# A change to a kernel

A Trainium2 kernel in raw Bass. Each change is traced through the code before it is run; then its result is given, and at the end why.

## The inputs

From the reference program:

~~~python
kernel_name = 'mk_macaron_d1_jaxref_r8_a2d548'
~~~

The reference program's inputs, by name, type and shape:

~~~text
L0_attn_x: float32 [16, 256, 128]
L0_attn_ln_w: float32 [128]
L0_attn_ln_b: float32 [128]
L0_attn_wq: float32 [16, 128, 8]
L0_attn_wk: float32 [16, 128, 8]
L0_attn_wv: float32 [16, 128, 8]
L0_attn_wo: float32 [128, 128]
L0_ffn_ln1_weight: float32 [128]
L0_ffn_ln1_bias: float32 [128]
L0_ffn_ln2_weight: float32 [128]
L0_ffn_ln2_bias: float32 [128]
L0_ffn_qkv_weight: float32 [256, 128]
L0_ffn_proj_weight: float32 [128, 128]
L0_ffn_router_weight: float32 [128, 8]
L0_ffn_moe_w1: float32 [8, 128, 512]
L0_ffn_moe_w2: float32 [8, 512, 128]
~~~

## The kernel

This version passes the check below. Parts that the changes do not touch are left out, as marked.

~~~python
from contextlib import ExitStack
import numpy as np
import concourse.bass as bass
from concourse import mybir
F32 = mybir.dt.float32
BF16 = mybir.dt.bfloat16
U32 = mybir.dt.uint32
I32 = mybir.dt.int32
ALU = mybir.AluOpType
ACT = mybir.ActivationFunctionType
AX = mybir.AxisListType
P = 128
EPS = 1e-5
HEADS, HD = 16, 8
SCALE = HD ** -0.5
NEG = -1e30
CREDIT = 32
def done(n):
    return n + (1 + CREDIT)
class Chain:
    def __init__(self, engine, sem):
        self.engine, self.sem, self.n = engine, sem, 0
    def __call__(self, ins):
        self.n += 1
        ins.then_inc(self.sem, 1)
        self.engine.wait_ge(self.sem, self.n)
def ahead_of(engine, count, ahead, rest):
    ahead(0, 0)
    with engine.Fori(0, count // 2 - 1) as i:
        for u in range(2):
            ahead(i * 2 + (u + 1), 1 - u)
            rest(i * 2 + u, u)
    ahead(count - 1, 1)
    rest(count - 2, 0)
    rest(count - 1, 1)
def bcast(ap, axis, n):
    wide = ap.unsqueeze(axis)
    shape = list(wide.shape)
    shape[axis] = n
    return wide.broadcast_to(shape)
def macaron_kernel(nc, x, at_ln_w, at_ln_b, wq, wk, wv, wo, ln1_w, ln1_b, ln2_w, ln2_b,
                   qkv_w, proj_w, router_w, moe_w1, moe_w2, out, stages=3):
    S, B, D = x.shape
    NT = S * B // P
    HALVES = B // P
    E, _, FF = moe_w1.shape
    FC = FF // P
    CAP = -(-S * B * 2 * 5 // (4 * E))
    CH = 2 * P
    NCH = CAP // CH
# ... lines 51 to 53 left out
    ROW = D + 4
    TOKEN, FIRST = D, D + 1
    N = S * B
    queues = [nc.dram_tensor(f"queue{i}", [E * CAP, ROW], F32).ap() for i in range(2)]
    answers = nc.dram_tensor("answers", [2 * N, D], F32).ap()
    q_parts = nc.dram_tensor("q_parts", [S, 3, D, B], BF16).ap()
    k_parts = nc.dram_tensor("k_parts", [S, 3, D, B], BF16).ap()
    zero_rows = nc.dram_tensor("zero_rows", [3, HEADS * B], BF16).ap()
    ctx = ExitStack()
    with ctx:
        def sb(name, shape, dt=F32):
            return ctx.enter_context(nc.sbuf_tensor(name, shape, dt))
        taken = []
        def sem(name):
            taken.append(nc.alloc_semaphore(name))
            return taken[-1]
        def recycle_semaphores():
            nc.clear_and_free_semaphores(taken)
            taken.clear()
            nc.all_engine_barrier()
        banks = [ctx.enter_context(nc.psum_tensor(f"bank{i}", [P, 512], F32)) for i in range(2)]
        st_ps = [ctx.enter_context(nc.psum_tensor(f"pair{i}", [P, 2, 512], F32)) for i in range(2)]
        banks += [ctx.enter_context(nc.psum_tensor(f"bank{i}", [P, 512], F32)) for i in (2, 3)]
        X = sb("X", [P, NT, D])
# ... lines 78 to 80 left out
        V = sb("V", [P, NT, D])
# ... lines 82 to 90 left out
        before = sb("before", [P, P])
# ... lines 92 to 106 left out
        filled = nc.alloc_semaphore("filled")
# ... lines 108 to 174 left out
            def _(pe):
                pe.wait_ge(loads, 16 * 14)
                pe.wait_ge(consts, 4)
                for i in range(2):
                    pe.transpose(banks[0][:, i * P:(i + 1) * P], qkv_in[i], ident[:, :])
                pe.transpose(banks[0][:, 2 * P:3 * P], proj_in, ident[:, :]).then_inc(wt_ps, 1)
# ... lines 181 to 195 left out
        def inverse_sqrt(chain, y, ve, t):
            dve = chain.engine
            chain(dve.tensor_scalar(y.bitcast(I32), ve.bitcast(I32), -0.5, float(0x5F3759DF), ALU.mult, ALU.add))
            for _ in range(3):
                chain(dve.scalar_tensor_tensor(t, y, -0.5, y, ALU.mult, ALU.mult))
                chain(dve.tensor_tensor(t, t, ve, ALU.mult))
                chain(dve.scalar_tensor_tensor(y, t, 1.5, y, ALU.add, ALU.mult))
        def norm_factors(chain, a, b, double):
            dve = chain.engine
            var, ve, t = (x_[:, a:b] for x_ in tiny[0:3])
            me, mo = stats[:, a:b, 1], stats[:, a:b, 4]
            chain(dve.tensor_tensor(t, me, mo, ALU.subtract))
            chain(dve.scalar_tensor_tensor(t, t, 0.25, t, ALU.mult, ALU.mult))
            chain(dve.tensor_tensor(var, stats[:, a:b, 2], stats[:, a:b, 5], ALU.add))
            chain(dve.scalar_tensor_tensor(var, var, 1.0 / D, t, ALU.mult, ALU.add))
            chain(dve.tensor_tensor(t, me, mo, ALU.add))
            chain(dve.tensor_scalar(mean[:, a:b], t, 0.5, None, ALU.mult))
            chain(dve.tensor_scalar(ve, var, EPS, None, ALU.add))
            inverse_sqrt(chain, r0[:, a:b], ve, t)
            if double:
                chain(dve.tensor_tensor(var, var, r0[:, a:b], ALU.mult))
                chain(dve.tensor_tensor(var, var, r0[:, a:b], ALU.mult))
                chain(dve.tensor_scalar(ve, var, EPS, None, ALU.add))
                inverse_sqrt(chain, r01[:, a:b], ve, t)
                chain(dve.tensor_tensor(r01[:, a:b], r01[:, a:b], r0[:, a:b], ALU.mult))
        def input_norm(dve, own):
            norm_factors(Chain(dve, own), 0, NT, True)
        sc = [sb(f"sc{i}", [P, HALVES, S, HEADS]) for i in range(4)]
        reduced = [sb(f"reduced{i}", [P, 512]) for i in range(2)]
        attnT = [sb(f"attnT{i}", [P, B]) for i in range(2)]
        mx = sb("mx", [P, HALVES, HEADS])
        den = sb("den", [P, HALVES, HEADS])
        logits = sb("logits", [P, NT, E])
        picks = [sb(f"pick{i}", [P, NT, E]) for i in range(2)]
        ranks = sb("ranks", [P, NT, E])
        tops = [sb(f"top{i}", [P, NT]) for i in range(2)]
        second = sb("second", [P, NT])
        gaps = sb("gaps", [P, NT])
        place = [sb(f"place{i}", [P, NT]) for i in range(2)]
        work = [sb(f"work{i}", [P, NT, E]) for i in range(2)]
        gate = [sb(f"gate{i}", [P, NT]) for i in range(2)]
        put_at = [sb(f"put_at{i}", [P, NT], U32) for i in range(2)]
        picked = sb("picked", [P, NT, E], BF16)
        picked_before = sb("picked_before", [P, E], BF16)
        answer_at = [sb(f"answer_at{i}", [P, 2], U32) for i in range(NCH)]
        choice = [sb(f"choice{i}", [P, 2]) for i in range(2)]
        w1s = [prodQ[0][:, 2 * i:2 * i + 2, :].rearrange("p a b -> p (a b)") for i in range(2)]
        w2s = [prodQ[0][:, 4 + 2 * i:6 + 2 * i, :].rearrange("p a (c f) -> p (a c) f", f=D) for i in range(2)]
        hidden = [prodQ[1][:, 4 * i:4 * i + 4, :] for i in range(2)]
        xe = [prodQ[1][:, 8 + 2 * i:10 + 2 * i, :].rearrange("p a b -> p (a b)")[:, 0:2 * ROW]
              .rearrange("p (a f) -> p a f", a=2) for i in range(2)]
        xeT = [prodQ[1][:, 12 + i, :] for i in range(2)]
        ye = [prodQ[1][:, 14 + i, :] for i in range(2)]
        def ffn_half(half, last):
            L = f"f{half}"
            def sm(name):
                return sem(f"{L}_{name}")
            queue = queues[half]
            G = NT // 4
            z_ready, zT_ps, zT_ready, qk_ps, q_copied, k_copied, v_ps, v_copied = credited = [
                sm(n) for n in ("z_ready", "zT_ps", "zT_ready", "qk_ps", "q_copied", "k_copied", "v_ps", "v_copied")]
            ln_own, coef = sm("ln_own"), sm("coef")
            shift = tiny[1]
            pz = [banks[0], banks[1]]
            pqk, pv = st_ps, [banks[2], banks[3]]
            with nc.Block() as block:
                @block.sync
                def _(sp):
                    for c in credited:
                        sp.sem_inc(c, CREDIT)
                @block.vector
                def _(dve):
                    def normalise(n, u):
                        dve.wait_ge(zT_ps, done(n - 2))
                        for k in range(4):
                            j = n * 4 + k
                            ins = dve.tensor_scalar(stageZ[u][:, k, :], X[:, bass.ds(j, 1), :],
                                                    mean[:, bass.ds(j, 1)], r01[:, bass.ds(j, 1)],
                                                    ALU.subtract, ALU.mult)
                        ins.then_inc(z_ready, 1)
                    def keep_k(n, u):
                        dve.wait_ge(qk_ps, done(n))
                        dve.tensor_copy(kT[:, bass.ds(n * 2, 2), :],
                                        pqk[u][:, 1, :].rearrange("p (s b) -> p s b", s=2)).then_inc(k_copied, 1)
                    input_norm(dve, ln_own)
                    dve.scalar_tensor_tensor(shift[:, :], mean[:, :], -1.0, r0[:, :], ALU.mult, ALU.mult)\
                       .then_inc(coef, 1)
                    ahead_of(dve, G, normalise, keep_k)
                @block.tensor
                def _(pe):
                    def turn(n, u):
                        pe.wait_ge(z_ready, done(n))
                        pe.wait_ge(zT_ready, done(n - 2))
                        for k in range(4):
                            ins = pe.transpose(pz[u][:, k * P:(k + 1) * P], stageZ[u][:, k, :], ident[:, :])
                        ins.then_inc(zT_ps, 1)
                    def project(n, u):
                        pe.wait_ge(zT_ready, done(n))
                        pe.wait_ge(q_copied, done(n - 2))
                        pe.wait_ge(k_copied, done(n - 2))
                        pe.matmul(pqk[u][:, 0, :], WqT[:, :], stageT[u][:, :], start=True, stop=True)
                        pe.matmul(pqk[u][:, 1, :], WkT[:, :], stageT[u][:, :], start=True, stop=True).then_inc(qk_ps, 1)
                        pe.wait_ge(v_copied, done(n - 2))
                        for k in range(4):
                            ins = pe.matmul(pv[u][:, k * P:(k + 1) * P], stageT[u][:, k * P:(k + 1) * P],
                                            WvT[:, :], start=True, stop=True)
                        ins.then_inc(v_ps, 1)
                    ahead_of(pe, G, turn, project)
                @block.scalar
                def _(act):
                    def scale(n, u):
                        act.wait_ge(zT_ps, done(n))
                        act.wait_ge(v_ps, done(n - 2))
                        act.activation(stageT[u][:, :], pz[u][:, :], ACT.Identity, bias=lnp[:, 1:2],
                                       scale=lnp[:, 0:1]).then_inc(zT_ready, 1)
                    def keep_qv(n, u):
                        act.wait_ge(qk_ps, done(n))
                        act.activation(qT[:, bass.ds(n * 2, 2), :],
                                       pqk[u][:, 0, :].rearrange("p (s b) -> p s b", s=2), ACT.Copy).then_inc(q_copied, 1)
                        act.wait_ge(v_ps, done(n))
                        act.activation(V[:, bass.ds(n * 4, 4), :],
                                       pv[u][:, :].rearrange("p (k f) -> p k f", k=4), ACT.Copy)\
                           .then_inc(v_copied, 1)
                        for k in range(4):
                            j = n * 4 + k
                            act.activation(H2[:, bass.ds(j, 1), :], X[:, bass.ds(j, 1), :], ACT.Identity,
                                           bias=shift[:, bass.ds(j, 1)], scale=r0[:, bass.ds(j, 1)])
                    act.wait_ge(coef, 1)
                    ahead_of(act, G, scale, keep_qv)
            groups = [(s, g) for s in range(S) for g in range(s // 8 + 1)]
            first = {s: groups.index((s, 0)) for s in range(S)}
            n_groups = {s: s // 8 + 1 for s in range(S)}
            def units(s, g):
                return min(4, s // 2 + 1 - 4 * g)
            prod_ready, red_ps, red_sb, tr_ps, sc_ready, centred, exped = (
                sm(n) for n in ("prod_ready", "red_ps", "red_sb", "tr_ps", "sc_ready", "centred", "exped"))
            probs_ready, pv_ready, pv_used, o_sb, y_ps, added, own = (
                sm(n) for n in ("probs_ready", "pv_ready", "pv_used", "o_sb", "y_ps", "added", "own"))
            pO, pY = st_ps[0][:, 0, :], st_ps[0][:, 1, :]
            BATCH = [(0, 8), (8, 16), (16, 24), (24, 28), (28, 32)]
            BATCHES = len(BATCH)
            ln2_own, queue_own, choice_own, placed = sm("ln2_own"), sm("queue_own"), sm("choice_own"), sm("placed")
            factors_ready = sm("factors_ready")
            z2_ready, z2T_ps, z2T_ready, lg_ps, lg_copied, picked_ready, ranks_ps, ranks_copied, \
                counted_before, scattered = (sm(n) for n in (
                    "z2_ready", "z2T_ps", "z2T_ready", "lg_ps", "lg_copied", "picked_ready", "ranks_ps",
                    "ranks_copied", "counted_before", "scattered"))
            pz2, plog = st_ps[1][:, 0, :], st_ps[1][:, 1, :]
            NORM = ROUTE = (9, 13, 17, 19, 21)
            RANK = (11, 15, 18, 20, 22)
            CHOOSE = (10, 14, 18, 20, 22)
            PLACE = (20, 22)
            LAGS = RANK[-1] + 1
            assert all(n == b // HALVES - 1 + 6 for n, (_, b) in zip(NORM, BATCH))
            def due(steps, i, do):
                if i in steps:
                    do(steps.index(i))
            POOLED = 3
            def normalised(engine, m):
                for j in range(*BATCH[m]):
                    ins = engine.tensor_scalar(Z2[:, j, 0:D], H2[:, j, :], mean[:, j:j + 1], r0[:, j:j + 1],
                                               ALU.subtract, ALU.mult)
                    if j % 4 == 3:
                        ins.then_inc(z2_ready, 1)
            def over_experts(chain, out_, values):
                engine = chain.engine
                if engine is nc.vector:
                    chain(engine.tensor_reduce(out_, values, AX.X, ALU.add))
                    return
                n = E // 2
                while n > 1:
                    chain(engine.tensor_tensor(values[:, :, 0:n], values[:, :, 0:n], values[:, :, n:2 * n], ALU.add))
                    n //= 2
                chain(engine.tensor_tensor(out_, values[:, :, 0], values[:, :, 1], ALU.add))
            def choose(chain, m):
                engine = chain.engine
                a, b = BATCH[m]
                engine.wait_ge(lg_copied, m + 1)
                lg, wk = logits[:, a:b, :], work[0][:, a:b, :]
                for k in range(2):
                    top, r = tops[k][:, a:b], Z2[:, a:b, FIRST] if k == 0 else second[:, a:b]
                    chain(engine.tensor_reduce(top, lg, AX.X, ALU.max))
                    chain(engine.tensor_tensor(wk, lg, bcast(top, 2, E), ALU.is_equal))
                    chain(engine.tensor_tensor(wk, wk, bcast(rank_of[:, :], 1, b - a), ALU.mult))
                    chain(engine.tensor_reduce(r, wk, AX.X, ALU.max))
                    chain(engine.tensor_tensor(picks[k][:, a:b, :], wk, bcast(r, 2, E), ALU.is_equal))
                    if k == 0:
                        chain(engine.tensor_scalar(wk, picks[0][:, a:b, :], NEG, None, ALU.mult))
                        chain(engine.tensor_tensor(lg, lg, wk, ALU.add))
                engine.tensor_tensor(picked[:, a:b, :], picks[0][:, a:b, :], picks[1][:, a:b, :], ALU.add)\
                    .then_inc(picked_ready, 1)
                engine.wait_ge(picked_ready, m + 1)
                chain(engine.tensor_tensor(gaps[:, a:b], tops[1][:, a:b], tops[0][:, a:b], ALU.subtract))
            def find_places(chain, m):
                engine = chain.engine
                a, b = BATCH[m]
                wk, spare, rk = work[0][:, a:b, :], work[1][:, a:b, :], ranks[:, a:b, :]
                engine.wait_ge(counted_before, m + 1)
                engine.wait_ge(ranks_copied, m + 1)
                chain(engine.tensor_scalar(spare, rk, float(CAP), 4.0 * E * CAP, ALU.is_ge, ALU.mult))
                chain(engine.tensor_tensor(wk, rk, spare, ALU.add))
                chain(engine.tensor_tensor(wk, wk, bcast(expert_base[:, :], 1, b - a), ALU.add))
                for k in range(2):
                    chain(engine.tensor_tensor(spare, picks[k][:, a:b, :], wk, ALU.mult))
                    over_experts(chain, place[k][:, a:b], spare)
                    chain(engine.tensor_copy(put_at[k][:, a:b], place[k][:, a:b]))
                engine.sem_inc(placed, 1)
                if m + 1 < BATCHES:
                    n = (b - a) // 2
                    chain(engine.tensor_tensor(spare[:, 0:n, :], picked[:, a:a + n, :], picked[:, a + n:b, :], ALU.add))
                    while n > 1:
                        n //= 2
                        chain(engine.tensor_tensor(spare[:, 0:n, :], spare[:, 0:n, :], spare[:, n:2 * n, :], ALU.add))
                    engine.tensor_tensor(picked_before[:, :], picked_before[:, :], spare[:, 0, :], ALU.add)\
                        .then_inc(counted_before, 1)
                    engine.wait_ge(counted_before, m + 2)
            with nc.Block() as block:
                @block.vector
                def _(dve):
                    chain = Chain(dve, own)
                    def qk_product(s):
                        n = 2 * (s // 2 + 1)
                        if s >= 2:
                            dve.wait_ge(red_ps, first[s - 2] + n_groups[s - 2])
                        dve.tensor_tensor(prodQ[s % 2][:, 0:n, :], bcast(qT[:, s, :], 1, n), kT[:, 0:n, :],
                                          ALU.mult).then_inc(prod_ready, 1)
                    def centre(s):
                        n = s + 1
                        dve.wait_ge(sc_ready, first[s] + n_groups[s])
                        chain(dve.tensor_reduce(mx[:, :, :], sc[s % 4][:, :, 0:n, :].rearrange("p a t h -> p a h t"),
                                                AX.X, ALU.max))
                        dve.tensor_tensor(sc[s % 4][:, :, 0:n, :], sc[s % 4][:, :, 0:n, :], bcast(mx[:, :, :], 2, n),
                                          ALU.subtract).then_inc(centred, 1)
                    def normalise(s):
                        n = s + 1
                        dve.wait_ge(exped, s + 1)
                        chain(dve.tensor_reduce(den[:, :, :], sc[s % 4][:, :, 0:n, :].rearrange("p a t h -> p a h t"),
                                                AX.X, ALU.add))
                        chain(dve.reciprocal(den[:, :, :], den[:, :, :]))
                        dve.tensor_tensor(sc[s % 4][:, :, 0:n, :], sc[s % 4][:, :, 0:n, :], bcast(den[:, :, :], 2, n),
                                          ALU.mult).then_inc(probs_ready, 1)
                    def pv_product(s, a):
                        n = s + 1
                        dve.wait_ge(probs_ready, s + 1)
                        if s:
                            dve.wait_ge(pv_used, 2 * s + a - 1)
                        dve.tensor_tensor(prodV[a][:, 0:n, :].rearrange("p t (h d) -> p t h d", d=HD),
                                          bcast(sc[s % 4][:, a, 0:n, :], 3, HD),
                                          V[:, a:a + 2 * s + 1:2, :].rearrange("p t (h d) -> p t h d", d=HD),
                                          ALU.mult).then_inc(pv_ready, 1)
                    def add(s):
                        dve.wait_ge(y_ps, s + 1)
                        h = H2[:, 2 * s:2 * s + 2, :]
                        dve.tensor_tensor(h, h, pY[:, 0:B].rearrange("p (a f) -> p a f", a=HALVES),
                                          ALU.add).then_inc(added, 1)
                    ln2_chain, queue_chain = Chain(dve, ln2_own), Chain(dve, choice_own)
                    def statistics(m):
                        a, b = BATCH[m]
                        dve.wait_ge(added, b // HALVES)
                        for j in range(a, b):
                            ins = dve.bn_stats(stats[:, j, :], H2[:, j, :])
                        ln2_chain(ins)
                    def factors(m):
                        norm_factors(ln2_chain, *BATCH[m], False)
                        dve.sem_inc(factors_ready, 1)
                        if m >= POOLED:
                            normalised(dve, m)
                    for i in range(LAGS):
                        if i < S:
                            qk_product(i)
                        due(NORM, i, statistics)
                        if 0 <= i - 3 < S:
                            pv_product(i - 3, 0)
                        due(NORM, i, factors)
                        if 0 <= i - 1 < S:
                            centre(i - 1)
                        if 0 <= i - 3 < S:
                            pv_product(i - 3, 1)
                        if 0 <= i - 2 < S:
                            normalise(i - 2)
                        if 0 <= i - 5 < S:
                            add(i - 5)
                        due(CHOOSE, i, lambda k: choose(queue_chain, k))
                        due(PLACE, i, lambda k: find_places(queue_chain, POOLED + k))
                @block.tensor
                def _(pe):
                    def reduce_heads(s):
                        pe.wait_ge(prod_ready, s + 1)
                        for g in range(n_groups[s]):
                            n = first[s] + g
                            if n >= 2:
                                pe.wait_ge(red_sb, n - 1)
                            for j in range(units(s, g)):
                                u = 4 * g + j
                                ins = pe.matmul(banks[n % 2][32 * j:32 * j + 32, :], select[:, :],
                                                prodQ[s % 2][:, 2 * u:2 * u + 2, :].rearrange("p t b -> p (t b)"),
                                                start=True, stop=True)
                            ins.then_inc(red_ps, 1)
                    def to_columns(s):
                        for g in range(n_groups[s]):
                            n = first[s] + g
                            m = 32 * units(s, g)
                            pe.wait_ge(red_sb, n + 1)
                            if n >= 2:
                                pe.wait_ge(sc_ready, n - 1)
                            for c in range(4):
                                ins = pe.transpose(banks[2 + n % 2][:, c * P:c * P + m],
                                                   reduced[n % 2][0:m, c * P:(c + 1) * P], ident[0:m, 0:m])
                            ins.then_inc(tr_ps, 1)
                    def sum_pv(s, a):
                        pe.wait_ge(pv_ready, 2 * s + a + 1)
                        if a == 0 and s:
                            pe.wait_ge(o_sb, s)
                        for t in range(s + 1):
                            ins = pe.matmul(pO[:, a * P:(a + 1) * P], prodV[a][:, t, :], ident[:, :],
                                            start=(t == 0), stop=(t == s))
                        ins.then_inc(pv_used, 1)
                    def project(s):
                        pe.wait_ge(o_sb, s + 1)
                        if s:
                            pe.wait_ge(added, s)
                        for a in range(HALVES):
                            ins = pe.matmul(pY[:, a * P:(a + 1) * P], attnT[s % 2][:, a * P:(a + 1) * P],
                                            WpT[:, :], start=True, stop=True)
                        ins.then_inc(y_ps, 1)
                    def route(m):
                        for g in range(BATCH[m][0] // 4, BATCH[m][1] // 4):
                            pe.wait_ge(z2_ready, g + 1)
                            if g:
                                pe.wait_ge(z2T_ready, g)
                            for k in range(4):
                                ins = pe.transpose(pz2[:, k * P:(k + 1) * P], Z2[:, 4 * g + k, 0:D], ident[:, :])
                            ins.then_inc(z2T_ps, 1)
                            pe.wait_ge(z2T_ready, g + 1)
                            at = 4 * g - BATCH[m][0]
                            if at == 0 and m:
                                pe.wait_ge(lg_copied, m)
                                pe.wait_ge(ranks_copied, m)
                            for k in range(4):
                                ins = pe.matmul(plog[:, (at + k) * E:(at + k + 1) * E], stageT[g % 2][:, k * P:(k + 1) * P],
                                                Wr[:, :], start=True, stop=True)
                            ins.then_inc(lg_ps, 1)
                    def rank(m):
                        pe.wait_ge(picked_ready, m + 1)
                        pe.wait_ge(counted_before, m + 1)
                        a, b = BATCH[m]
                        mine = picked[:, a:b, :].rearrange("p n e -> p (n e)")
                        out_ = plog[:, P:P + (b - a) * E]
                        pe.matmul(out_, beforeb[:, :], mine, start=True, stop=False, skip_group_check=True)
                        for d in range(1, b - a):
                            pe.matmul(out_[:, d * E:], onesb[:, :], mine[:, 0:(b - a - d) * E], start=False, stop=False,
                                      skip_group_check=True)
                        pe.matmul(out_, onesb[:, :], bcast(picked_before[:, :], 1, b - a), start=False, stop=True,
                                  skip_group_check=True).then_inc(ranks_ps, 1)
                    for i in range(LAGS):
                        if i < S:
                            reduce_heads(i)
                        if 0 <= i - 3 < S:
                            sum_pv(i - 3, 0)
                        if i < S:
                            to_columns(i)
                        due(RANK, i, rank)
                        if 0 <= i - 3 < S:
                            sum_pv(i - 3, 1)
                        due(ROUTE, i, route)
                        if 0 <= i - 4 < S:
                            project(i - 4)
                @block.gpsimd
                def _(pool):
                    chain = Chain(pool, queue_own)
                    pool.memset(picked_before[:, :], 0.0).then_inc(counted_before, 1)
                    pool.wait_ge(counted_before, 1)
                    for m in range(BATCHES):
                        if m < POOLED:
                            pool.wait_ge(factors_ready, m + 1)
                            normalised(pool, m)
                            find_places(chain, m)
                        else:
                            pool.wait_ge(placed, m + 1)
                        if m == 0:
                            pool.wait_ge(filled, 16 * 3)
                        for k in range(2):
                            for j in range(*BATCH[m]):
                                pool.indirect_dma_start(
                                    queue, bass.IndirectOffsetOnAxis(ap=put_at[k][:, j:j + 1], axis=0),
                                    Z2[:, j, :], None, bounds_check=E * CAP - 1, oob_is_err=False)\
                                    .then_inc(scattered, 16)
                    pool.wait_ge(scattered, 16 * 2 * NT)
                @block.scalar
                def _(act):
                    def scale_z2(m):
                        for g in range(BATCH[m][0] // 4, BATCH[m][1] // 4):
                            act.wait_ge(z2T_ps, g + 1)
                            if g >= 2:
                                act.wait_ge(lg_ps, g - 1)
                            act.activation(stageT[g % 2][:, :], pz2, ACT.Identity, bias=lnp[:, 3:4],
                                           scale=lnp[:, 2:3]).then_inc(z2T_ready, 1)
                    def keep_logits(m):
                        a, b = BATCH[m]
                        act.wait_ge(lg_ps, b // 4)
                        act.activation(logits[:, a:b, :], plog[:, 0:(b - a) * E].rearrange("p (k e) -> p k e", e=E),
                                       ACT.Copy).then_inc(lg_copied, 1)
                    def keep_ranks(m):
                        a, b = BATCH[m]
                        act.wait_ge(ranks_ps, m + 1)
                        act.activation(ranks[:, a:b, :], plog[:, P:P + (b - a) * E]
                                       .rearrange("p (n e) -> p n e", e=E), ACT.Copy).then_inc(ranks_copied, 1)
                    for i in range(LAGS):
                        if i < S:
                            for g in range(n_groups[i]):
                                n, m = first[i] + g, 32 * units(i, g)
                                act.wait_ge(red_ps, n + 1)
                                if n >= 2:
                                    act.wait_ge(tr_ps, n - 1)
                                act.activation(reduced[n % 2][0:m, :], banks[n % 2][0:m, :], ACT.Copy)\
                                   .then_inc(red_sb, 1)
                        if 0 <= i - 1 < S:
                            s = i - 1
                            act.wait_ge(centred, s + 1)
                            e = sc[s % 4][:, :, 0:s + 1, :]
                            act.activation(e, e, ACT.Exp, scale=SCALE).then_inc(exped, 1)
                        if i < S:
                            for g in range(n_groups[i]):
                                n, m = first[i] + g, units(i, g)
                                act.wait_ge(tr_ps, n + 1)
                                if i >= 4:
                                    act.wait_ge(pv_ready, 2 * (i - 3))
                                for par in range(2):
                                    src = banks[2 + n % 2][:, 2 * par * P:2 * (par + 1) * P]
                                    src = src.rearrange("p (a j h) -> p a j h", a=HALVES, h=32)[:, :, 0:m, 0:HEADS]
                                    t0 = 8 * g + par
                                    ins = act.activation(sc[i % 4][:, :, t0:t0 + 2 * m - 1:2, :], src, ACT.Copy)
                                ins.then_inc(sc_ready, 1)
                        due(ROUTE, i, scale_z2)
                        if 0 <= i - 3 < S:
                            s = i - 3
                            act.wait_ge(pv_used, 2 * s + 2)
                            if s >= 2:
                                act.wait_ge(y_ps, s - 1)
                            act.activation(attnT[s % 2][:, :], pO[:, 0:B], ACT.Copy).then_inc(o_sb, 1)
                        due(ROUTE, i, keep_logits)
                        due(RANK, i, keep_ranks)
            NPAIR, NC2 = E // 2, 2 * NCH
            w_in = [sm(f"w_in{u}") for u in range(2)]
            xe_in = [sm(f"xe_in{u}") for u in range(2)]
            ye_out = [sm(f"ye_out{u}") for u in range(2)]
            counted, choice_own, gap_exp, gate_own = sm("counted"), sm("at_own"), sm("gap_exp"), sm("gate_own")
            xeT_ps, xeT_ready, h_ps, h_ready, y2_ps, y2_copied, ye_free, at_ready = credited = [sm(n) for n in (
                "xeT_ps", "xeT_ready", "h_ps", "h_ready", "y2_ps", "y2_copied", "ye_free", "at_ready")]
            px, py = [banks[0], banks[1]], [banks[2], banks[3]]
            with nc.Block() as block:
                @block.sync
                def _(sp):
                    for c in credited:
                        sp.sem_inc(c, CREDIT)
                    with sp.Fori(0, NPAIR) as i:
                        for u in range(2):
                            sp.wait_ge(y2_ps, done(i * NC2 + (u * NCH - NCH - 1)))
                            sp.dma_start(w1s[u], moe_w1[bass.ds(i * 2 + u, 1), :, :].rearrange("e p f -> p (e f)"))\
                              .then_inc(w_in[u], 16)
                            sp.dma_start(w2s[u], moe_w2[bass.ds(i * 2 + u, 1), :, :]
                                         .rearrange("e (c p) f -> p (e c) f", p=P)).then_inc(w_in[u], 16)
                            for c in range(NCH):
                                n = i * NC2 + (u * NCH + c)
                                q = u * NCH + c
                                sp.wait_ge(xeT_ps, done(n - 2))
                                sp.wait_ge(at_ready, done(n - 2))
                                sp.dma_start(xe[q % 2], queue[bass.ds(n * CH, CH), :]
                                             .rearrange("(a p) f -> p a f", p=P)).then_inc(xe_in[q % 2], 16)
                @block.tensor
                def _(pe):
                    def turn(i, q):
                        i, q = i + q // NC2, q % NC2
                        n, b = i * NC2 + q, q % 2
                        pe.wait_ge(xe_in[b], i * (16 * NCH) + 16 * (q // 2 + 1))
                        pe.wait_ge(xeT_ready, done(n - 2))
                        for a in range(2):
                            ins = pe.transpose(px[b][:, a * P:(a + 1) * P], xe[b][:, a, 0:D], ident[:, :])
                        ins.then_inc(xeT_ps, 1)
                    def up(i, q):
                        i, q = i + q // NC2, q % NC2
                        n, b, u = i * NC2 + q, q % 2, q // NCH
                        pe.wait_ge(xeT_ready, done(n))
                        pe.wait_ge(h_ready, done(n - 2))
                        if q % NCH == 0:
                            pe.wait_ge(w_in[u], i * 32 + 32)
                        for f in range(FC):
                            ins = pe.matmul(st_ps[b][:, :, :].rearrange("p a c -> p (a c)")[:, f * CH:(f + 1) * CH],
                                            w1s[u][:, f * P:(f + 1) * P], xeT[b], start=True, stop=True)
                        ins.then_inc(h_ps, 1)
                    def down(i, q):
                        n, b, u = i * NC2 + q, q % 2, q // NCH
                        pe.wait_ge(h_ready, done(n))
                        pe.wait_ge(y2_copied, done(n - 2))
                        for a in range(2):
                            for f in range(FC):
                                ins = pe.matmul(py[b][:, a * P:(a + 1) * P],
                                                hidden[b][:, f, a * P:(a + 1) * P],
                                                w2s[u][:, f, :], start=(f == 0), stop=(f == FC - 1))
                        ins.then_inc(y2_ps, 1)
                    turn(0, 0)
                    up(0, 0)
                    turn(0, 1)
                    with pe.Fori(0, NPAIR - 1) as i:
                        for q in range(NC2):
                            up(i, q + 1)
                            turn(i, q + 2)
                            down(i, q)
                    for q in range(NC2):
                        if q + 1 < NC2:
                            up(NPAIR - 1, q + 1)
                        if q + 2 < NC2:
                            turn(NPAIR - 1, q + 2)
                        down(NPAIR - 1, q)
                @block.scalar
                def _(act):
                    act.activation(gaps[:, :], gaps[:, :], ACT.Exp).then_inc(gap_exp, 1)
                    with act.Fori(0, NPAIR) as i:
                        for q in range(NC2):
                            n = i * NC2 + q
                            act.wait_ge(h_ps, done(n))
                            act.wait_ge(y2_ps, done(n - 2))
                            act.activation(hidden[q % 2].rearrange("p a b -> p (a b)"),
                                           st_ps[q % 2][:, :, :].rearrange("p a c -> p (a c)"),
                                           ACT.Gelu).then_inc(h_ready, 1)
                @block.vector
                def _(dve):
                    def scale(i, q):
                        n, b = i * NC2 + q, q % 2
                        dve.wait_ge(xeT_ps, done(n))
                        dve.wait_ge(h_ps, done(n - 2))
                        dve.tensor_scalar(xeT[b], px[b][:, 0:CH], lnp[:, 2:3], lnp[:, 3:4],
                                          ALU.mult, ALU.add).then_inc(xeT_ready, 1)
                        i, q = i + q // NC2, q % NC2
                        dve.wait_ge(ye_free, done(n - NCH))
                        dve.tensor_scalar(choice[b][:, :], xe[b][:, :, FIRST],
                                          rank_of[:, bass.ds(i * 2 + q // NCH, 1)], float(N),
                                          ALU.not_equal, ALU.mult).then_inc(choice_own, 1)
                        dve.wait_ge(choice_own, n + 1)
                        dve.tensor_tensor(answer_at[q % NCH][:, :], choice[b][:, :], xe[b][:, :, TOKEN], ALU.add)\
                           .then_inc(at_ready, 1)
                    def keep(i, q):
                        n, b = i * NC2 + q, q % 2
                        dve.wait_ge(y2_ps, done(n))
                        dve.wait_ge(ye_free, done(n - 2))
                        dve.tensor_copy(ye[b], py[b][:, 0:CH]).then_inc(y2_copied, 1)
                    chain, t = Chain(dve, gate_own), tiny[0][:, :]
                    dve.wait_ge(gap_exp, 1)
                    chain(dve.tensor_scalar(t, gaps[:, :], 1.0, None, ALU.add))
                    chain(dve.reciprocal(gate[0][:, :], t))
                    chain(dve.tensor_tensor(gate[1][:, :], gate[0][:, :], gaps[:, :], ALU.mult))
                    for k in range(2):
                        chain(dve.scalar_tensor_tensor(gate[k][:, :], place[k][:, :], 2.0 * E * CAP, gate[k][:, :],
                                                       ALU.is_lt, ALU.mult))
                    scale(0, 0)
                    scale(0, 1)
                    with dve.Fori(0, NPAIR - 1) as i:
                        for q in range(NC2):
                            scale(i, q + 2)
                            keep(i, q)
                    for q in range(NC2):
                        if q + 2 < NC2:
                            scale(NPAIR - 1, q + 2)
                        keep(NPAIR - 1, q)
                @block.gpsimd
                def _(pool):
                    with pool.Fori(0, NPAIR) as i:
                        for q in range(NC2):
                            n = i * NC2 + q
                            pool.wait_ge(y2_copied, done(n))
                            pool.sem_inc(counted, 1)
                            for a in range(2):
                                pool.indirect_dma_start(
                                    answers, bass.IndirectOffsetOnAxis(ap=answer_at[q % NCH][:, a:a + 1], axis=0),
                                    ye[q % 2][:, a * D:(a + 1) * D], None, bounds_check=2 * N - 1, oob_is_err=False)\
                                    .then_inc(ye_out[q % 2], 16)
                            if q:
                                pool.wait_ge(ye_out[(q - 1) % 2], i * (32 * NCH) + 32 * ((q - 1) // 2 + 1))
                                pool.sem_inc(ye_free, 1)
                        pool.wait_ge(ye_out[(NC2 - 1) % 2], i * (32 * NCH) + 32 * NCH)
                        pool.sem_inc(ye_free, 1)
            PIECE = 4
            got = [sm(f"got{k}") for k in range(NT // PIECE)]
            mixed, own2, stored = sm("mixed"), sm("own2"), sm("stored")
            rows = [m[:, :, :].rearrange("p s (a f) -> p (s a) f", f=D) for m in (qT, kT)]
            by_choice = answers.rearrange("(k n p) f -> k p n f", k=2, p=P)
            with nc.Block() as block:
# ... lines 783 to 801 left out
                def _(act):
                    for j in range(0, NT, PIECE):
                        act.dma_start(rows[1][:, j:j + PIECE, :], by_choice[1][:, j:j + PIECE, :])\
                           .then_inc(got[j // PIECE], 16)
                @block.sync
                def _(sp):
                    for j in range(0, NT, PIECE):
                        sp.dma_start(rows[0][:, j:j + PIECE, :], by_choice[0][:, j:j + PIECE, :])\
                          .then_inc(got[j // PIECE], 16)
                    if last:
                        for g in range(NT // PIECE):
                            sp.wait_ge(mixed, g + 1)
                            sp.dma_start(outv[:, g * PIECE:(g + 1) * PIECE, :], X[:, g * PIECE:(g + 1) * PIECE, :])\
                              .then_inc(stored, 16)
                        sp.wait_ge(stored, 16 * (NT // PIECE))
        PART_Q, PART_K = (0, 0, 1, 1, 0, 2), (0, 1, 0, 1, 2, 0)
        MROW = 64
        KB = B // P
# ... lines 820 to 824 left out
        PT = [prodV[i // 2][:, :, :].rearrange(flat)[:, (i % 2) * 1024:(i % 2 + 1) * 1024]
# ... lines 826 to 839 left out
        def attention_half():
            def sm(name):
                return sem(f"at_{name}")
            grow, shift = tiny[0], tiny[1]
            class At:
                def __init__(self, i, c):
                    self.i, self.c = i, c
                    self.b, self.v, self.turn = i * 3 + c, c % 3, i + c // 3
                def next(self, k=1):
                    return At(self.i, self.c + k)
            PERB = 13 * 16
            cleared = sm("cleared")
            stack_in = [sm(f"stack_in{u}") for u in range(3)]
            def load(sp, at):
                for r in range(6):
                    for stack, src, p_ in ((qs, q_parts, PART_Q), (ks, k_parts, PART_K)):
                        sp.dma_start(stack[at.v][HD * r:HD * (r + 1), :, :],
                                     src[bass.ds(at.b, 1), p_[r], :, :]
                                     .rearrange("a (h d) t -> d (a h) t", d=HD)).then_inc(stack_in[at.v], 16)
                sp.dma_start(qs[at.v][MROW:MROW + 3, :, :].rearrange("p h t -> p (h t)"), zero_rows)\
                  .then_inc(stack_in[at.v], 16)
            G = NT // 4
# ... lines 862 to 899 left out
                    def normalise(n, u):
                        dve.wait_ge(zT_ps, done(n - 2))
                        for k in range(4):
                            j = n * 4 + k
                            ins = dve.tensor_scalar(stageZ[u][:, k, :], X[:, bass.ds(j, 1), :],
                                                    mean[:, bass.ds(j, 1)], r01[:, bass.ds(j, 1)],
                                                    ALU.subtract, ALU.mult)
                        ins.then_inc(z_ready, 1)
                    def leave_rest(n, u):
                        dve.wait_ge(hi_ready, done(n))
                        dve.wait_ge(lo_ready, done(n - 2))
                        for w in range(2):
                            ins = dve.tensor_tensor(rest[w][u], pqk[u][:, w, :], parts[w][u][:, 0, :], ALU.subtract)
                        ins.then_inc(rest_ready, 1)
# ... lines 914 to 941 left out
                    def turn(n, u):
                        pe.wait_ge(z_ready, done(n))
                        pe.wait_ge(zT_ready, done(n - 2))
                        for k in range(4):
                            ins = pe.transpose(pz[u][:, k * P:(k + 1) * P], stageZ[u][:, k, :], ident[:, :])
                        ins.then_inc(zT_ps, 1)
# ... lines 948 to 960 left out
                    def scale(n, u):
                        act.wait_ge(zT_ps, done(n))
                        act.wait_ge(v_ps, done(n - 2))
                        act.activation(stageT[u][:, :], pz[u][:, :], ACT.Identity, bias=lnp[:, 5:6],
                                       scale=lnp[:, 4:5]).then_inc(zT_ready, 1)
# ... lines 966 to 985 left out
            PAIRS = HEADS // 2
            LAG = 2
            def maxima_at(at, pr):
                of, h = (at.next(), HEADS // 2 + 2 * pr) if pr < PAIRS // 2 else (at.next(2), 2 * pr - HEADS // 2)
                return [(of, h), (of, h + 1)] if exists(of) else []
# ... lines 991 to 998 left out
            def use(b, k):
                if k == MAXIMA and isinstance(b, int) and b == 0:
                    return 1
                return b * 7 + (k - 3)
            def sum_use(b, g):
                return use(b, SUM0 + g) if g < 2 else use(b + 1, SUM2 + g - 2)
            def exists(at):
                return not isinstance(at.b, int) or at.b < S
            def all_sequences(engine, sequence):
                sequence(At(0, 0), True, False)
                with engine.Fori(0, (S - 4) // 3) as i:
                    for c in range(1, 4):
                        sequence(At(i, c), False, False)
                for b in range(S - 3, S):
                    sequence(At(0, b), False, b == S - 1)
# ... lines 1014 to 1018 left out
                    def send_maxima(at):
                        sp.wait_ge(mp_ready, done(at.b))
                        for c in range(3):
                            sp.dma_start(qs[at.v][MROW + c:MROW + c + 1, :, :], m_parts[:, c:c + 1, :])\
                              .then_inc(m_in[at.v], 16)
                    def sequence(at, first, last):
                        if exists(at.next(2)):
                            sp.wait_ge(st_done, done(at.b * PAIRS - 1))
                            load(sp, at.next(2))
                        if not last:
                            send_maxima(at.next())
# ... lines 1030 to 1033 left out
                    def wait_count(s_, value):
                        pool.wait_ge(s_, value)
                        pool.sem_inc(counted, 1)
                    def spread_v(at):
                        wait_count(pv_done, done((at.b - 2) * PAIRS - 1))
                        for a in range(KB):
                            ins = pool.tensor_copy(Vp[at.v][:, a, :, 0:HD],
                                                   V[:, bass.ds(at.b * KB + a, 1), :]
                                                   .rearrange("p a (h d) -> p (a h) d", d=HD))
                        ins.then_inc(vp_ready, 1)
                    def sequence(at, first, last):
                        for pr in range(PAIRS):
                            wait_count(exp_done, done(at.b * PAIRS + pr))
                            diag = PT[pr % 4].rearrange("p j (c s) -> p (j c) s", s=P)[:, 0:8:2, :]
                            pool.affine_select(out=diag, in_=diag, compare_op=ALU.is_ge, fill=0.0, base=0,
                                               pattern=[[0, 4], [1, P]], channel_multiplier=-1)\
                                .then_inc(masked, 1)
                            if pr == 3 and not last:
                                spread_v(at.next())
# ... lines 1053 to 1069 left out
                    def maxima_rows(b, n):
                        pe.wait_ge(m_ready, done(b))
                        pe.wait_ge(shared_free, done(n - 1))
                        for a in range(KB):
                            ins = pe.transpose(shared[0:HEADS, a * P:(a + 1) * P], negm[:, a, :], ident[:, :])
                        ins.then_inc(shared_ps, 1)
# ... lines 1076 to 1100 left out
                    def sums_to_tokens(at, g, skipped=0):
                        pe.wait_ge(sums_copied, done(at.b * 4 + g))
                        pe.wait_ge(shared_free, done(sum_use(at.b, g) - 1 - skipped))
                        for a in range(KB):
                            ins = pe.transpose(shared[:, a * P:(a + 1) * P], sums[g % 2][:, a * P:(a + 1) * P],
                                               ident[:, :])
                        ins.then_inc(shared_ps, 1)
                    def turn_heads(at, skipped=0):
                        pe.wait_ge(heads_done, done(at.b * 4 + 3))
                        pe.wait_ge(shared_free, done(use(at.b + 1, TURN) - 1 - skipped))
                        for a in range(KB):
                            ins = pe.transpose(shared[:, a * P:(a + 1) * P], heads_out[at.v][:, a, :], ident[:, :])
                        ins.then_inc(shared_ps, 1)
                    def project(at, skipped=0):
                        pe.wait_ge(outT_ready, done(at.b))
                        pe.wait_ge(shared_free, done(use(at.b + 1, OUT) - 1 - skipped))
                        for a in range(KB):
                            ins = pe.matmul(shared[:, a * P:(a + 1) * P], heads_outT[:, a * P:(a + 1) * P],
                                            Woa[:, :], start=True, stop=True)
                        ins.then_inc(shared_ps, 1)
# ... lines 1121 to 1163 left out
                    def copy_sums(at, g, skipped=0):
                        act.wait_ge(pv_done, done(at.b * PAIRS + (2 * g + 1)))
                        act.wait_ge(shared_ps, done(sum_use(at.b, g - 2) - skipped if g >= 2
                                                 else sum_use(at.b - 1, g + 2)))
                        act.activation(sums[g % 2], pv_bank[:, 0:B], ACT.Copy).then_inc(sums_copied, 1)
                    def copy_heads(at, skipped=0):
                        act.wait_ge(shared_ps, done(use(at.b + 1, TURN) - skipped))
                        act.activation(heads_outT, shared[:, 0:B], ACT.Copy).then_inc(shared_free, 1)
                        act.wait_ge(shared_free, done(use(at.b + 1, TURN) - skipped))
                        act.sem_inc(outT_ready, 1)
# ... lines 1174 to 1191 left out
                    def maxima(b, h):
                        n = b * HEADS + h
                        if h == 0:
                            dve.wait_ge(m_ready, done(b - 1))
                        dve.wait_ge(s_ps, done(n))
                        dve.tensor_reduce(mx3[:, h, :], s_bank[h % 2][:, 0:3 * P].rearrange("p (c t) -> p c t", c=3),
                                          AX.X, ALU.max, negate=True).then_inc(s_max, 1)
                    def combine(b):
                        dve.wait_ge(s_max, done(b * HEADS + (HEADS - 1)))
                        dve.tensor_copy(negm[:, 0, :], mx3[:, :, 0])
                        dve.tensor_tensor(negm[:, 1, :], mx3[:, :, 1], mx3[:, :, 2], ALU.min).then_inc(m_ready, 1)
# ... lines 1203 to 1227 left out
                    def add(at, skipped=0):
                        dve.wait_ge(shared_ps, done(use(at.b + 1, OUT) - skipped))
                        xb = X[:, bass.ds(at.b * KB, KB), :]
                        dve.tensor_tensor(xb, xb, shared[:, 0:B].rearrange("p (a f) -> p a f", a=KB), ALU.add)\
                           .then_inc(shared_free, 1)
                        dve.wait_ge(shared_free, done(use(at.b + 1, OUT) - skipped))
                        for a in range(KB):
                            dve.bn_stats(stats[:, bass.ds(at.b * KB + a, 1), :], X[:, bass.ds(at.b * KB + a, 1), :])
# ... lines 1236 to 1273 left out
                    def _(sp):
                        sp.dma_start(outv, X[:, :, :]).then_inc(stored, 16)
                        sp.wait_ge(stored, 16)
# ... lines 1277 to 1283 left out
_INS = ["L0_attn_x", "L0_attn_ln_w", "L0_attn_ln_b", "L0_attn_wq", "L0_attn_wk", "L0_attn_wv", "L0_attn_wo",
        "L0_ffn_ln1_weight", "L0_ffn_ln1_bias", "L0_ffn_ln2_weight", "L0_ffn_ln2_bias", "L0_ffn_qkv_weight",
        "L0_ffn_proj_weight", "L0_ffn_router_weight", "L0_ffn_moe_w1", "L0_ffn_moe_w2"]
_OUTS = [((16, 256, 128), "float32")]
def kernel(**inputs):
# ... lines 1289 to 1294 left out
    for name in _INS:
        a = _np.ascontiguousarray(inputs[name])
        arrays[f"in_{name}_dram"] = a
        args.append(nc.dram_tensor(f"in_{name}_dram", a.shape, _mybir.dt.from_np(a.dtype), kind="ExternalInput").ap())
    for i, (shape, dtype) in enumerate(_OUTS):
        dt = _mybir.dt.from_np(_np.dtype(dtype))
        args.append(nc.dram_tensor(f"out_{i}_dram", shape, dt, kind="ExternalOutput").ap())
# ... lines 1302 to 1306 left out
~~~

## The check

Each version is built for the chip and then run in the instruction-level simulator with its race detector on. The run must end, and the outputs must be finite and agree with the reference within bounds. A version can fail by a data race, a semaphore race, a deadlock, NaN or inf, wrong values, a read of memory that it has not written, or a refusal by the build. The simulator fills memory that was never written with NaN and refuses most reads of bytes that still belong to an earlier tile.

## Change 1, to the kernel above

~~~diff
--- before.py
+++ after.py
@@ -342,7 +342,7 @@
                     "ranks_copied", "counted_before", "scattered"))
             pz2, plog = st_ps[1][:, 0, :], st_ps[1][:, 1, :]
             NORM = ROUTE = (9, 13, 17, 19, 21)
-            RANK = (11, 15, 18, 20, 22)
+            RANK = (11, 15, 19, 20, 22)
             CHOOSE = (10, 14, 18, 20, 22)
             PLACE = (20, 22)
             LAGS = RANK[-1] + 1
~~~

### Trace

1. The diff has one hunk. It changes `RANK` from `(11, 15, 18, 20, 22)` to `(11, 15, 19, 20, 22)`. `RANK` drives `due(RANK, i, rank)` on the tensor queue and `due(RANK, i, keep_ranks)` on the scalar queue. Batch 2 moves from step 18 to step 19. It touches `plog` (second bank of `st_ps[1]`), `ranks`, and the semaphores `ranks_ps` and `ranks_copied`. `LAGS` stays 23.

2. Does `steps.index(i)` still choose one batch per step? The entries 11, 15, 19, 20, 22 are distinct, so each batch 0 to 4 runs once on each queue. Both queues read the same tuple, so their batch counts agree.

3. Step 19 now belongs to both tuples, since `ROUTE` is `(9, 13, 17, 19, 21)`. Its fourth entry gives `route(3)`, `scale_z2(3)` and `keep_logits(3)`. Before the edit, the steps for batch 2's ranks (18) and batch 3's logits (19) were apart. The order inside step 19 therefore matters.

4. First trips: `route(0)` at 9, `rank(0)` at 11, `route(1)` at 13. `route(1)` waits `ranks_copied` for 1, and `keep_ranks(0)` is issued on the scalar queue at step 11, ahead of its step 13. Likewise `route(2)` at 17 needs 2, supplied by `keep_ranks(1)` at step 15. Those trips are untouched.

5. Tensor queue at i=19. `reduce_heads`, `sum_pv`, `to_columns` and `project` are all outside S=16. What remains is `rank(2)`, then `route(3)`. `rank(2)` waits `picked_ready` for 3, supplied by `choose(2)` on the vector queue at step 18, and `counted_before` for 3 (memset, then `find_places` 0 and 1 on gpsimd). Both are available, so `ranks_ps` reaches 3.

6. `route(3)` runs g in range(6, 7). It waits `z2_ready` for 7: six from gpsimd's batches 0 to 2 (24 columns, one per four), and one from `normalised(dve, 3)` at vector step 19. It waits `z2T_ready` for 6, transposes, raises `z2T_ps` to 7, and waits `z2T_ready` for 7. Then `at = 24 - 24 = 0` and m=3, so `pe.wait_ge(lg_copied, m)` and `pe.wait_ge(ranks_copied, m)` both need 3. Only afterwards come the logits matmuls and the seventh `lg_ps` increment.

7. Scalar queue at i=19. The order printed is `due(ROUTE, i, scale_z2)`, then `due(ROUTE, i, keep_logits)`, then `due(RANK, i, keep_ranks)`. `scale_z2(3)` waits `z2T_ps` for 7 and `lg_ps` for 5. Routes 0 to 2 cover g=0..5, giving `lg_ps` 6, so it passes and sets `z2T_ready` to 7. `keep_logits(3)` then does `act.wait_ge(lg_ps, b // 4)` with b=28, a wait for 7.

8. Can `lg_ps` reach 7? Its only increment is `ins.then_inc(lg_ps, 1)` in `route`, once per g. The seventh is g=6, behind the wait for `ranks_copied` 3 in step 6. Can `ranks_copied` reach 3? Its only increment is in `keep_ranks`, with batches 0 and 1 giving 2. The third is `keep_ranks(2)`, now behind `keep_logits(3)` on the same in-order scalar queue. The Trainium skill describes each engine as its own instruction stream, so a blocked wait holds every later instruction of that stream. The cycle is closed: tensor waits for the scalar's third rank copy, scalar waits for the tensor's seventh logits group.

9. Could another engine break it? Gpsimd's `find_places(2)` waits `ranks_copied` for 3 and also stops, but increments neither semaphore. The vector queue reaches `choose(3)` at step 20 and waits `lg_copied` for 4, stopping too. Neither has an increment of `lg_ps` or `ranks_copied`.

10. Is there a PSUM race sooner? `rank(2)` writes the bank of `plog` after `picked_ready` 3, which follows `choose(2)` and its `lg_copied` 3. The scalar's earlier read of that bank, `keep_logits(2)`, has thus finished. `route(3)` never reaches its `plog` write. This question closes without a fault.

11. Later trips need no weight: `route(4)` at 21 would have found `keep_ranks(3)` at 20. The cycle in step 8 depends only on program order and counts, so it is met on every schedule in the first `ffn_half`. The forecast is a hang, with no earlier fault found in the printed lines.

Verdict before the run: it deadlocks (chance of passing: 2 in 100).

### Result

The version deadlocked.

~~~text
DeadlockException: Deadlock detected!
simulate(): machine quiescent with 48 timeline(s) still parked — deadlock:
  core 0 I-1328: parked on SemWait { wait: SyncWait { sync_type: semaphore, id: 131, ant_name: Some("f0_y_ps"), wait_mode: sem_ge_imm, wait_value: Some(16), wait_reg: None }, receive_overhead_ns: 7 }
  core 0 I-2223: parked on SemWait { wait: SyncWait { sync_type: semaphore, id: 146, ant_name: Some("f0_ranks_copied"), wait_mode: sem_ge_imm, wait_value: Some(3), wait_reg: None }, receive_overhead_ns: 29 }
[cut]
~~~

## Trying a fix

Step 8 holds: `f0_ranks_copied` at 3 awaits `keep_ranks(2)`, stuck behind `keep_logits(3)`. `f0_y_ps` at 16 is `add(15)`, awaiting `project(15)` behind `route(3)`. The printed message is cut. Issuing the rank copy before the logits copy supplies the third count and keeps batch 2 at step 19.

~~~diff
--- before.py
+++ after.py
@@ -634,6 +634,6 @@
                                 act.wait_ge(y_ps, s - 1)
                             act.activation(attnT[s % 2][:, :], pO[:, 0:B], ACT.Copy).then_inc(o_sb, 1)
+                        due(RANK, i, keep_ranks)
                         due(ROUTE, i, keep_logits)
-                        due(RANK, i, keep_ranks)
             NPAIR, NC2 = E // 2, 2 * NCH
             w_in = [sm(f"w_in{u}") for u in range(2)]
~~~

At step 19 `keep_ranks(2)` needs only `ranks_ps` 3, which `rank(2)` raises ahead of `route(3)`. It then frees both `route(3)` and `find_places(2)`, and `keep_logits(3)` gets `lg_ps` 7. The write of `plog` still follows the copy through `ranks_copied`. No other step lies in both tuples, so the swap alters nothing elsewhere. The remaining risk is a semaphore race from the later rank, but the fourth counts are ordered after the waits for three. Chance of passing: 94 in 100.

The patched version passed the check.

The run confirms that the swap clears the deadlock and raises no race. It was not run on a chip. The patch cures the fault by reordering two calls. It adds no wait and gives up no part of the change: batch 2's rank stays at step 19. Only step 19 is in both `RANK` and `ROUTE`, so the printed lines show no other place to mend.

## Why change 1 failed

The rule is that two in-order queues must not each hold, behind a wait, the increment that the other one's wait needs. It comes from the code's waits and from the Trainium skill's overview of the architecture: each engine has its own instruction stream, synchronised through semaphores.

Before the change, `keep_ranks(2)` ran at step 18, a step ahead of `keep_logits(3)`.

A chip would hang too (not run).

The trace in hindsight. The forecast was right, by the right cause; step 8 decided it, and the patched version's pass bears it out.

Step 5 is false: "`reduce_heads`, `sum_pv`, `to_columns` and `project` are all outside S=16". `project` is called while i - 4 < 16, and 19 - 4 = 15, so `project(15)` is due after `route(3)`.

Step 9 is false: "The vector queue reaches `choose(3)` at step 20 and waits `lg_copied` for 4". `add(15)` comes first in step 20 and waits there for `project(15)`.

Neither slip affects the cycle. No step used left-out lines.

To carry over. When a schedule entry is moved into a step that another stage already uses, compare the call order in that step on both queues: an increment that the other engine awaits must not stand behind a wait for work that the other engine issues only after its own wait.
